# A change to a kernel

A Trainium2 kernel in raw Bass. Each change is traced through the code before it is run; then its result is given, and at the end why.

## The inputs

From the reference program:

~~~python
kernel_name = 'mk_gnn_resnorm_d2_gnn_r8_989f23'
~~~

The reference program's inputs, by name, type and shape:

~~~text
x: float32 [12500, 64]
src: int32 [400000]
dst: int32 [400000]
edge_attr_64: float32 [400000, 64]
L0_gnn_W1_l: float32 [64, 64]
L0_gnn_b1_l: float32 [64]
L0_gnn_W1_r: float32 [64, 64]
L0_gnn_W2_l: float32 [64, 64]
L0_gnn_b2_l: float32 [64]
L0_gnn_W2_r: float32 [64, 64]
L1_gnn_Wq: float32 [64, 64]
L1_gnn_bq: float32 [64]
L1_gnn_Wk: float32 [64, 64]
L1_gnn_bk: float32 [64]
L1_gnn_We: float32 [64, 64]
L1_gnn_be: float32 [64]
L1_gnn_Wv: float32 [64, 64]
L1_gnn_bv: float32 [64]
~~~

## The kernel

This version passes the check below. Parts that the changes do not touch are left out, as marked.

~~~python
from contextlib import ExitStack
import numpy as np
import concourse.bass as bass
from concourse import mybir
F32 = mybir.dt.float32
BF16 = mybir.dt.bfloat16
F16 = mybir.dt.float16
I32 = mybir.dt.int32
ALU = mybir.AluOpType
ACT = mybir.ActivationFunctionType
AX = mybir.AxisListType.X
ENG = mybir.EngineType
P = 128
D = 64
HEADS = 4
HD = D // HEADS
K = 5
SLOTS = 5
SPLIT = 3
ROW = SPLIT * D
PAIRS = -(-K // 2)
CH = 7
SUBS = 5
EE_A, EE_B = 3, 2
# ... lines 25 to 31 stand in the diff
NUMBERS = 4
PARTS = ((0, 3), (3, 5))
EPS = 1e-5
def program(nc, x, edges, dst, W1l, b1, W1r, W2l, b2, W2r, Wq, bq, Wk, bk, We, be, Wv, bv, edge_attr, out):
    N = x.shape[0]
    E = dst.shape[0]
    NB = -(-N // P)
# ... lines 39 to 41 left out
    G = E // GE
    TURNS = G // SLOTS
    BIG = TURNS // SUBS
    RING = SUBS * SLOTS
    CHUNKS = NB // CH
    WIDE = TURNS // 15 * 15
    ZEROED = NB // (BIG - 1)
    GC = TURNS
    GS = G - GC
    SUM_RING = SUBS * SUM_SLOTS
    ROWS = SUBS * W
    HALF = NB // 2
    assert G * GE == E and TURNS * SLOTS == G and CHUNKS * CH == NB and TURNS <= P and REST > 0
    assert NB <= P and G * (NB - 1) < 1 << 16 and BIG * SUBS == TURNS and (EE_A + EE_B) * TURNS == G and AHEAD <= SLOTS
    assert GS == BIG * SUM_RING and 2 * HALF == NB and HALF * W <= 512 and NB * W <= 1024 and ROWS <= P and W <= P
    assert GC * NB < 1 << 16 and NB <= 1 << 7
# ... lines 58 to 61 left out
    span_dram = nc.dram_tensor("span_dram", (4, TURNS, SLOTS), I32, kind="Internal").ap()
    with ExitStack() as ctx:
        def sb(name, shape, dt):
            return ctx.enter_context(nc.sbuf_tensor(name, shape, dt))
        def psum(name, shape, dt=F32):
            return ctx.enter_context(nc.psum_tensor(name, shape, dt))
# ... lines 68 to 72 left out
        node_q = sb("node_q", [P, NB, ROW], BF16)
# ... lines 74 to 76 left out
        counted_src = sb("counted_src", [P, GC * K], I32)
        kv = sb("kv", [P, SLOTS, K, 2 * D], F32)
        kv_space = kv[:].rearrange("p u k f -> p (u k f)")
        sum_rows = kv_space[:, 0:(SLOTS + 1) * K * (D + 1)].rearrange("p (u k f) -> p u k f", u=SLOTS + 1, k=K)
        tiles_a, tiles_b = ((end - first) * EE_A for first, end in PARTS)
        sums_space = node_q[:].rearrange("p b f -> p (b f)").bitcast(F32)
        at = EE_A * 2 * PAIRS * D
        attr = sums_space[:, 0:at].rearrange("p (i f) -> p i f", i=EE_A)
        edge_space = sb("edge_space", [P, max(tiles_b, SLOTS) * K * D], F32)
        ee_out = (sums_space[:, at:at + tiles_a * K * D].rearrange("p (i f) -> p i f", i=tiles_a),
                  edge_space[:, 0:tiles_b * K * D].rearrange("p (i f) -> p i f", i=tiles_b))
        at += tiles_a * K * D
        counts = sums_space[:, at:at + NB * ROWS].rearrange("p (b r) -> p b r", b=NB)
        many = sums_space[:, at:at + NB * W]
        many16 = sums_space[:, at + NB * W:at + 3 * NB * W // 2].bitcast(F16)
        assert at + NB * ROWS <= NB * ROW // 2
        ee_in = edge_space[:, 0:SLOTS * K * D].rearrange("p (u k f) -> p u k f", u=SLOTS, k=K)
        hot = sb("hot", [P, SLOTS, K, P], BF16)
        attention_space = sb("attention_space", [P, K * P // 2 + K * D], F32)
        kqe = attention_space[:, K * P // 2:].rearrange("p (k f) -> p k f", k=K)
        attrT = sb("attrT", [P, PAIRS, P], F32)
# ... lines 98 to 105 stand in the diff
        assert (SLOTS + 1) * K * (D + 1) + K * P <= SLOTS * K * 2 * D
# ... lines 107 to 113 stand in the diff
            assert spare_at[0] <= SLOTS * K * D
            part = late[:, spare_at[0] - count:spare_at[0]]
            return part if dt == F32 else part.bitcast(dt)
        place, pair, offset, beyond = (spare(SUBS * K) for _ in range(4))
        place_i, block_i, ring_src = (spare(SUBS * K, I32) for _ in range(3))
        outside = spare(2 * K).rearrange("p (m k) -> p m k", m=2)
        row_place = spare(3 * SUBS).rearrange("p (m s) -> p m s", m=3)
        row_node = spare(SUBS)
# ... lines 122 to 128 stand in the diff
        hot32_x = after_h[:, at:at + K * P].rearrange("p (k n) -> p k n", k=K)
        at += K * P
        hotT_x = after_h[:, at:at + K * P // 2].bitcast(BF16).rearrange("p (k n) -> p k n", k=K)
        at += K * P // 2
        q_block_x = after_h[:, at:at + ROW // 2].bitcast(BF16)
        at += ROW // 2
# ... lines 135 to 138 left out
        q_block = after_h[:, at:at + SLOTS * ROW // 2].bitcast(BF16).rearrange("p (u f) -> p u f", u=SLOTS)
        at += SLOTS * ROW // 2
        apart, apart_x = after_h[:, at:at + K * P], after_h[:, at + K * P:at + 2 * K * P]
        assert at + 2 * K * P <= NB * 2 * D
        squares = after_h[:, NB * D:].rearrange("p (b f) -> p b f", b=NB)
        stage = between[:, 0:CH * 2 * D].rearrange("p (i f) -> p i f", i=CH)
        stageT = between[:, CH * 2 * D:CH * 4 * D].rearrange("p (i f) -> p i f", i=CH)
        mid = between[:, CH * 4 * D:CH * 5 * D].rearrange("p (i f) -> p i f", i=CH)
        assert 2 * D == P and CH * 5 * D <= K * NB * W // 2
        total = sb("total", [P, 2, CH], F32)
        raw_queries = message[:].rearrange("p u k d -> p (u k d)")[:, 0:3 * CH * D].rearrange("p (a i f) -> p a i f", a=3, i=CH)
        assert 3 * CH <= SLOTS * K
# ... lines 151 to 155 left out
        base = sb("base", [P, NB], F32)
        opposite = sb("opposite", [P, NB], F32)
        unit = sb("unit", [P, 1], F32)
        assert 10 * D <= CH * 2 * D
# ... lines 160 to 172 left out
        span = sb("span", [TURNS, 5, SLOTS], I32)
        dst_all = node_h[0:TURNS].rearrange("p b f -> p (b f)").bitcast(I32)[:, 0:SLOTS * GE].rearrange(
# ... lines 175 to 177 left out
        at = 3 * (G + 1)
        irow = later[:, at:at + 4 * G].bitcast(I32).rearrange("p (m g) -> p m g", m=4)
        at += 4 * G
        before = later[:, at:at + G + 1].bitcast(I32)
        at += G + 1
        srow_s = later[:, at:at + 3 * (GS + 1)].rearrange("p (m g) -> p m g", m=3)
        at += 3 * (GS + 1)
        before_s = later[:, at:at + GS + 1].bitcast(I32)
        at += GS + 1
        crow = later[:, at:at + 8 * (GC + 1)].rearrange("p (m g) -> p m g", m=8)
        at += 8 * (GC + 1)
        crow_i = later[:, at:at + 2 * GC].bitcast(I32).rearrange("p (m g) -> p m g", m=2)
        at += 2 * GC
        window_row = later[:, at:at + 2 * GC].rearrange("p (m g) -> p m g", m=2)
        assert at + 2 * GC <= NB * 2 * D
        table = sb("table", [1, G + QUERIES + 8], I32)
        tables = attention_space[0:1].bitcast(I32)
        sum_table, counted_table = tables[:, 0:GS + 8], tables[:, GS + 8:GS + 8 + SUBS + GC]
        assert GS + 8 + SUBS + GC <= K * P // 2 + K * D
# ... lines 197 to 200 left out
        ps_q = psum("ps_q", [P, 512])
        ps_kv = psum("ps_kv", [P, 1024])
        ps_query = (ps_q, ps_kv[:, 512:1024], ps_e, ps_kv[:, 0:512], ps_sum)
        ps_node = [bank[:, K * D:(K + 1) * D] for bank in ps_query]
        assert len(ps_query) == SLOTS and QUERIES + 1 < SLOTS
        ps_main = [bank[:, half * (D + 1):(half + 1) * (D + 1)] for bank in (ps_sum, ps_q) for half in range(2)]
        ps_extra = ps_hot32[:, 0:D]
# ... lines 208 to 215 stand in the diff
        columns = ps_t[:, 896:1024]
        weight = ps_t[:, 0:K * HEADS]
        kq = ps_t[:, 64:64 + K * D].rearrange("p (k f) -> p k f", k=K)
        assert CH * P <= 896
        HALVES = ((0, 4), (4, CH))
        kvq_parts = [(0, 2, ps_kv[:, 0:512]), (2, 2, ps_kv[:, 512:1024]), (4, 2, ps_e[:]), (6, 1, ps_hot32[:])]
        assert sum(count for _, count, _ in kvq_parts) == CH
        def halves_of(banks):
            return [(first, end, bank[:, 0:(end - first) * P]) for (first, end), bank in zip(HALVES, banks)]
        one_banks = (halves_of((ps_t[:, 0:512], ps_sum[:])), halves_of((ps_kv[:, 0:512], ps_kv[:, 512:1024])))
        one_products = (ps_q, ps_e)
# ... lines 227 to 229 left out
        for c in range(-1, CHUNKS + 1):
            two_order += [("normed", c - 1, half) for half in range(2) if 0 <= c - 1]
            two_order += [("rows", c + 1, half) for half in range(2) if c + 1 < CHUNKS]
        def two_use(kind, c, half):
            at = two_order.index((kind, c, half))
# ... lines 235 to 255 left out
        def hold(engine):
            engine.nop(nofuse=True)
        class Pass:
            def __init__(self, name):
                self.got = [sem(f"{name}_got{u}") for u in range(SLOTS)]
                self.hot = sem(f"{name}_hot")
                self.summed = sem(f"{name}_summed")
                self.step = sem(f"{name}_step")
                self.added = sem(f"{name}_added")
                if name != "att":
                    self.x_hot, self.x_summed, self.x_added = (sem(f"{name}_x_{n}") for n in ("hot", "summed", "added"))
                    self.pair_hot, self.counted, self.copied = (sem(f"{name}_{n}") for n in ("pair_hot", "counted", "copied"))
                    self.rows, self.row_hot, self.row_summed = (sem(f"{name}_{n}") for n in ("rows", "row_hot", "row_summed"))
                    self.o_got, self.o_hot, self.o_summed, self.o_added, self.o_step = (
                        sem(f"{name}_o_{n}") for n in ("got", "hot", "summed", "added", "step"))
# ... lines 271 to 294 left out
        class Extra:
            def __init__(self):
                self.apart, self.hot_c = sem("x_apart"), sem("x_hot_c")
                self.query = sem("x_query")
                self.hot32, self.summed, self.added = sem("x_hot32"), sem("x_summed"), sem("x_added")
# ... lines 300 to 311 left out
        def counted_words(engine, turn, n):
            _, words = nc.values_load_multi_w_load_instructions(
                counted_table[0:1, bass.ds(turn + SUBS, n)],
                engines=[engine], min_val=0, max_val=2**31 - 1,
                skip_runtime_bounds_check_because="any word is one of the table's, which are not negative")
            return [((w >> 15) & 127, (w >> 8) & 127, (w >> 1) & 127, w & 1) for w in words]
        def sum_words(engine, turn, ahead, n):
            _, words = nc.values_load_multi_w_load_instructions(
                sum_table[0:1, bass.ds(turn * SUM_SLOTS + (BEHIND + 1 - ahead), n)],
                engines=[engine], min_val=0, max_val=2**31 - 1,
                skip_runtime_bounds_check_because="any word is one of the table's, which are not negative")
            return [(w & 65535, (w >> 16) & 127, w >> 23) for w in words]
        def group_words(engine, turn, ahead, n):
            _, words = nc.values_load_multi_w_load_instructions(
                table[0:1, bass.ds(turn * SLOTS + (QUERIES + 1 - ahead), n)],
                engines=[engine], min_val=0, max_val=2**31 - 1,
                skip_runtime_bounds_check_because="any word is one of the table's, which are not negative")
            return [(w & 65535, (w >> 16) & 127, w >> 23) for w in words]
# ... lines 330 to 341 stand in the diff
            return nc.s_assert_within(
                b, 0, NB - 1, skip_runtime_bounds_check_because="blocks come from destinations below N, by the table")
        def over_features(a):
            return a.rearrange("p (i o) -> p i o", o=1).to_broadcast([P, CH, D])
        @block.sync
        def _(sp):
            first_sources = PARTS[0][1] * SUM_SLOTS
            sp.dma_start(src_ids[:, 0:first_sources, :], edges_v[:, GC:GC + first_sources, 0:K]).then_inc(ids_in, 16)
            dst_v = dst.rearrange("(q r e) -> q r e", q=TURNS, r=SLOTS)
            for first, end in ((0, WIDE), (WIDE, TURNS)):
                sp.dma_start(dst_all[first:end], dst_v[first:end]).then_inc(dst_landed, 16)
            for i, w in enumerate((W1l, W1r, W2l, W2r, Wk, Wv, Wq, We, We)):
                sp.dma_start(w_in[:, i, :], w).then_inc(w_landed, 16)
            for i, b in enumerate((bk, bv, bq)):
                sp.dma_start(wkvq[D:D + 1, i * D:(i + 1) * D], b.rearrange("(o d) -> o d", o=1)).then_inc(w_landed, 16)
            sp.dma_start(be_row[:, 0, :], be.rearrange("(o d) -> o d", o=1)).then_inc(w_landed, 16)
            for i, b in enumerate((b1, b2)):
                sp.dma_start(bias[:, i, :], b.rearrange("(o d) -> o d", o=1).to_broadcast([P, D])).then_inc(w_landed, 16)
# ... lines 360 to 368 left out
            def load_destinations(first, count):
                sp.dma_start(dst_ids[:, bass.ds(first * K, count * K)].rearrange("p (g k) -> p g k", g=count),
                             edges_v[:, bass.ds(first, count), K:2 * K]).then_inc(dst_in, 16)
            def load_edges(ring):
                load_destinations(ring * SUM_RING + GC, SUM_RING)
# ... lines 374 to 378 left out
            def feed_sums(p, phase, first_e, per):
                def refill(j, T, ring, rings, following, sources):
# ... lines 381 to 384 left out
                    for part, (_, end) in enumerate(PARTS):
                        if j + 1 == end:
                            sp.wait_ge(p.summed, (T * SUBS + end) * SUM_SLOTS + FREE)
                            if sources:
                                load_sources(part, ring, 2 * (phase * BIG + rings) + part, SUM_SLOTS, GC)
# ... lines 390 to 392 left out
                with sp.Fori(0, BIG - 2) as T:
# ... lines 394 to 398 left out
                if not phase:
                    sp.wait_ge(dst_in, 16 * 3 * BIG)
                    sp.dma_start(dst_ids[:, G * K:].rearrange("p (g k) -> p g k", g=AHEAD), edges_v[:, 0:AHEAD, K:2 * K]).then_inc(dst_in, 16)
                for T in (BIG - 2, BIG - 1):
                    for j in range(SUBS):
                        refill(j, T, (T + 1) % BIG, T + 1, T * SUBS + j + 1 < TURNS, not (phase and T == BIG - 1))
                if phase:
                    for part in range(len(PARTS)):
                        load_sources(part, 0, 2 * (2 * BIG) + part, SLOTS, 0)
            def feed_attention(p):
                sp.wait_ge(d_kvq.stored, 16 * CHUNKS)
                def load_ids(g, u):
                    sp.dma_start(edge_ids[:, u, :], dst[bass.ds(g * GE, GE)].rearrange("(o e) -> o e", o=1).to_broadcast([P, GE])).then_inc(p.ids[u], 16)
# ... lines 412 to 428 left out
                sp.wait_ge(ee_stored, 16 * 2 * BIG * len(PARTS) + 16)
# ... lines 430 to 464 left out
        def _(pool):
# ... lines 466 to 479 left out
            def gather(p, through, phase, table_rows, into, width):
# ... lines 481 to 492 left out
                def ring(T, first_slots_free, slots):
                    for j in range(SUBS):
                        for part, (first, _) in enumerate(PARTS):
                            if j == first:
                                pool.wait_ge(ids_in, T * (16 * len(PARTS)) + 16 * (phase * BIG * len(PARTS) + part + 1))
                        for u in range(slots):
# ... lines 499 to 508 left out
                            for k in range(K):
                                row_gather(into[:, at % SLOTS, k, 0:width], src_ids[:, at, k:k + 1], p.got[at % SLOTS])
                if phase == 2:
                    with pool.Fori(0, BIG) as T:
                        ring(T, False, SLOTS)
                elif phase:
                    with pool.Fori(0, BIG) as T:
                        ring(T, False, SUM_SLOTS)
                else:
                    ring(0, True, SUM_SLOTS)
                    with pool.Fori(1, BIG) as T:
                        ring(T, False, SUM_SLOTS)
# ... lines 521 to 536 left out
            gather(sum_x, sum_x.summed, 0, x, sum_rows, D)
            pool.wait_ge(d_one.stored, 16 * CHUNKS)
            gather(sum_h, sum_h.summed, 1, h_rows, sum_rows, D)
# ... lines 540 to 549 left out
        def _(pe):
# ... lines 551 to 560 left out
            nc.tensor.matmul(ps_e[:, 0:2 * GC], srow[:, 0, 0:P], window_row.rearrange("p m g -> p (m g)"), start=True, stop=True).then_inc(windows_spread, 1)
            def sum_group(to, one_hots, u, done):
                for k in range(K):
                    mm = nc.tensor.matmul(to[:, 0:D + 1], one_hots[:, k, :], sum_rows[:, u, k, :],
                                          start=(k == 0), stop=(k == K - 1))
                mm.then_inc(done, 1)
# ... lines 567 to 572 left out
            def edge_products(e):
                pe.wait_ge(ee_copied, e + 2)
                nc.tensor.matmul(ps_e[:, 0:PAIRS * P], ones16[:], be_parts[:].rearrange("p i d -> p (i d)"), start=True, stop=False)
                for pair in range(PAIRS):
                    mm = nc.tensor.matmul(ps_e[:, pair * P:(pair + 1) * P], attrT[:, pair, :], we2[:],
                                          start=False, stop=(pair == PAIRS - 1))
                mm.then_inc(ee_made, 1)
            def sum_pairs(p, phase, first_e, per, nodes, width, rows_there, there):
                assert per < SUM_SLOTS
                def count_tile(T, s, k):
                    i = T * (SUBS * K) + (s * K + k)
# ... lines 584 to 590 stand in the diff
                                              start=(k == 0), stop=(k == K - 1))
                    mm.then_inc(p.counted, 1)
                def count_rows(T, first, end):
                    if first == 0:
                        pe.wait_ge(p.copied, T * SUBS + SUBS + 1)
                        pe.wait_ge(rows_there, there)
                    for b in range(first, end):
                        mm = nc.tensor.matmul(ps_rows[:, 0:width], counts[:, b, :], nodes[:, b, D:D + width],
# ... lines 599 to 609 stand in the diff
                    with pe.If(some):
                        pe.wait_ge(p.o_got, skipped * (16 * K) + 16 * K)
                        hold(pe)
                        with pe.Fori(0, NB) as b:
                            n = skipped * NB + b
                            pe.wait_ge(p.o_added, n + 1)
                            pe.wait_ge(p.o_hot, n + 1)
                            hold(pe)
                            sum_group(ps_further, sum_hot_x, SLOTS, p.o_summed)
                with pe.Fori(0, BIG) as T:
                    for j in range(SUBS):
                        t = T * SUBS + j
                        words = sum_words(ENG.PE, t, 0, SUM_SLOTS)
                        for u in range(SUM_SLOTS):
                            at = j * SUM_SLOTS + u
                            before, first, more = words[u]
                            g = t * SUM_SLOTS + u
                            pe.wait_ge(p.got[at % SLOTS], (T * (SUM_RING // SLOTS) + at // SLOTS) * (16 * K) + 16 * K)
# ... lines 628 to 633 stand in the diff
                                count_rows(T, *blocks_at[at])
                            with pe.If(more):
                                with pe.Fori(0, more) as i:
                                    n = before + i
                                    pe.wait_ge(p.x_added, n + 1)
                                    pe.wait_ge(p.x_hot, n + 1)
                                    hold(pe)
                                    sum_group(ps_further, sum_hot_x, at % SLOTS, p.x_summed)
                            if at in beyond_at:
                                sum_beyond(T, beyond_at[at])
                            if u in made_at[per]:
                                edge_products(t * per + (first_e + made_at[per].index(u)))
# ... lines 646 to 654 stand in the diff
                tp.then_inc(done, 1)
            def layer_one(d):
                def turn(c):
                    pe.wait_ge(d.meant, c + 1)
                    for half, (first, end, bank) in enumerate(one_banks[c % 2]):
# ... lines 660 to 662 left out
                def multiply(c):
                    to = one_products[c % 2]
# ... lines 665 to 667 left out
                    for i in range(CH):
                        mm = nc.tensor.matmul(to[:, i * D:(i + 1) * D], turned_rows[c % 2][:, i, :], w1[:], start=True, stop=True)
                    mm.then_inc(d.product, 1)
# ... lines 671 to 675 left out
            def layer_two(d, kvq):
                def turn(kind, c):
                    if kind == "rows":
# ... lines 679 to 681 left out
                    for half, (first, end) in enumerate(HALVES):
# ... lines 683 to 685 left out
                        if kind == "rows":
# ... lines 687 to 689 left out
                def multiply(c):
                    pe.wait_ge(d.copied, two_use("rows", c, 1)[0] + 1)
                    if c > 0:
                        pe.wait_ge(d.read, c)
                    for i in range(CH):
                        mm = nc.tensor.matmul(ps_q[:, i * D:(i + 1) * D], stageT[:, i, :], w2[:], start=True, stop=True)
                    mm.then_inc(d.product, 1)
                def keys_values_queries(c):
# ... lines 698 to 702 left out
                    for first, count, to in kvq_parts:
                        for i in range(count):
                            mm = nc.tensor.matmul(to[:, i * 3 * D:(i + 1) * 3 * D], stage[0:D + 1, first + i, :], wkvq[:],
                                                  start=True, stop=True)
                    mm.then_inc(kvq.product, 1)
                turn("rows", 0)
                for c in range(CHUNKS):
# ... lines 710 to 712 left out
                    if c + 1 < CHUNKS:
                        turn("rows", c + 1)
# ... lines 715 to 718 left out
            def query_rows(to, turned, block_rows):
                for k in range(K):
                    for s in range(SPLIT):
                        mm = nc.tensor.matmul(to[:, k * D:(k + 1) * D], turned[:, k, :], block_rows[:, s * D:(s + 1) * D],
                                              start=False, stop=False)
                return mm
            def queries(p, x, g, u, word):
# ... lines 726 to 734 left out
            def sum_messages(to, one_hots, messages):
                for k in range(K):
                    mm = nc.tensor.matmul(to, one_hots[:, k, :], messages[:, k, :], start=(k == 0), stop=(k == K - 1))
                return mm
            def extra_sums(x, word, u):
                before, first, more = word
                with pe.If(more):
                    with pe.Fori(0, more) as j:
                        pe.wait_ge(x.hot32, before + j + 1)
                        sum_messages(ps_extra, hot32_x, message[:, u]).then_inc(x.summed, 1)
            def attend(p, x):
                def turn(t, last):
                    words = group_words(ENG.PE, t, 1, SLOTS + QUERIES + 1)
# ... lines 748 to 756 left out
                words = group_words(ENG.PE, 0, 0, QUERIES)
# ... lines 758 to 764 left out
                sum_messages(ps_node[QUERIES], hot32[:, SLOTS - 1], message[:, SLOTS - 1]).then_inc(p.summed, 1)
# ... lines 766 to 774 left out
        def _(act):
# ... lines 776 to 796 left out
            def layer_two(d, kvq):
# ... lines 798 to 805 left out
                def keys_and_values(c):
                    act.wait_ge(kvq.product, c + 1)
                    for first, count, part in kvq_parts:
                        nc.scalar.copy(node_h[:, c * CH + first:c * CH + first + count, :],
                                       part[:, 0:count * 3 * D].rearrange("p (i f) -> p i f", i=count)[:, :, 0:2 * D]).then_inc(kvq.ready, 1)
# ... lines 811 to 823 left out
            def edge_tiles(p, first_e, per, parts_before):
                def copy_counts(T, s):
                    if s == 0:
                        act.wait_ge(p.rows, T + 1)
# ... lines 828 to 839 left out
                with act.Fori(0, BIG) as T:
                    for part, (first, end) in enumerate(PARTS):
                        for j in range(first, end):
                            for u in range(SUM_SLOTS):
# ... lines 844 to 847 left out
                                if u in made_at[per]:
                                    made = made_at[per].index(u)
# ... lines 850 to 866 left out
            def block_edges(apart, into, ids, b, done, count, ready):
                nc.scalar.activation(apart, ids, ACT.Square, bias=opposite[:, bass.ds(b, 1)]).then_inc(done, 1)
                act.wait_ge(done, count)
# ... lines 870 to 887 left out
            def weights(t, last):
                words = group_words(ENG.Activation, t, -(QUERIES + 1), SLOTS)
# ... lines 890 to 899 left out
            words = group_words(ENG.Activation, 0, 0, QUERIES + 1)
# ... lines 901 to 912 left out
        def _(dve):
            v = nc.vector
            class Steps:
                def __init__(self, s, base=0):
                    self.s, self.base, self.n = s, base, 0
                def link(self, ins):
                    ins.then_inc(self.s, 1)
                    self.n += 1
                    dve.wait_ge(self.s, self.base + self.n)
            st = Steps(setup)
            v.engine_nop().then_inc(att.scored, 1)
            v.engine_nop().then_inc(ee_stored, 16)
            for s in (ee_copied, ee_made, sum_x.x_added, sum_h.x_added):
                v.engine_nop().then_inc(s, 1)
            v.engine_nop().then_inc(extra.added, 1)
            v.engine_nop().then_inc(extra.query, 1)
            for p in (sum_x, sum_h):
                for _ in range(FREE):
                    v.engine_nop().then_inc(p.summed, 1)
                for _ in range(K):
                    v.engine_nop().then_inc(p.counted, 1)
                for one in (p.copied, p.rows, p.o_added):
                    v.engine_nop().then_inc(one, 1)
            for _ in range(SLOTS - 1):
                v.engine_nop().then_inc(att.message, 1)
# ... lines 938 to 976 left out
            v.engine_nop().then_inc(w_ready, 1)
# ... lines 978 to 990 left out
            v.tensor_copy(window_row[:, 0, :], irow[:, 2, 0:GC]).then_inc(windows_ready, 1)
            st.link(v.tensor_copy(srow_s[:, 1, 0:GS], irow[:, 0, GC:G]))
            st.link(v.tensor_tensor_scan(srow_s[:, 2, 1:GS + 1], srow[:, 0, 0:GS], srow_s[:, 1, 0:GS], 0.0, ALU.mult, ALU.add))
            st.link(v.tensor_copy(before_s, srow_s[:, 2, :]))
            v.tensor_copy(sum_table[:, GS + BEHIND + 1:GS + BEHIND + 2], before_s[:, GS:GS + 1])
            v.tensor_tensor(sum_table[:, BEHIND + 1:GS + BEHIND + 1], before_s[:, 0:GS], irow[:, 1, GC:G], ALU.bitwise_or)
            st.link(v.tensor_single_scalar(crow_i[:, 1, :], irow[:, 2, 0:GC], 7, ALU.arith_shift_right))
            v.tensor_copy(crow[:, 2, 0:GC], crow_i[:, 1, :])
            st.link(v.tensor_copy(crow[:, 0, 0:GC], irow[:, 3, 0:GC]))
            v.tensor_scalar(crow[:, 3, 0:GC], crow[:, 2, 0:GC], 1.0, float(NB - 1), ALU.add, ALU.min)
            st.link(v.tensor_tensor_scan(crow[:, 1, 1:GC + 1], srow[:, 0, 0:GC], crow[:, 0, 0:GC], 0.0, ALU.mult, ALU.add))
            st.link(v.scalar_tensor_tensor(crow[:, 4, 0:GC], crow[:, 1, 0:GC], float(1 << 15), crow[:, 0, 0:GC], ALU.mult, ALU.add))
            st.link(v.scalar_tensor_tensor(crow[:, 5, 0:GC], crow[:, 3, 0:GC], float(1 << 8), crow[:, 4, 0:GC], ALU.mult, ALU.add))
            st.link(v.scalar_tensor_tensor(crow[:, 6, 0:GC], crow[:, 2, 0:GC], 2.0, crow[:, 5, 0:GC], ALU.mult, ALU.add))
            v.tensor_copy(counted_table[:, SUBS:SUBS + GC], crow[:, 6, 0:GC])
            dve.wait_ge(windows_spread, 1)
            v.memset(window[:, :, 0:SUBS], 0.0)
            v.tensor_copy(window[:, :, SUBS:], ps_e[:, 0:2 * GC].rearrange("p (m g) -> p m g", m=2)).then_inc(table_ready, 1)
# ... lines 1009 to 1016 left out
            def one_hot(g, b, into):
                return v.scalar_tensor_tensor(into, dst_ids[:, bass.ds(g * K, K)].rearrange("p (k o) -> p k o", o=1).to_broadcast([P, K, P]),
                                              base[:, bass.ds(b, 1)], columns.rearrange("p (o n) -> p o n", o=1).to_broadcast([P, K, P]),
                                              ALU.subtract, ALU.is_equal)
            def add_rows(b, sums, nodes, count_edges):
                if count_edges:
                    v.tensor_tensor(degree[:, bass.ds(b, 1)], degree[:, bass.ds(b, 1)], sums[:, D:D + 1], ALU.add)
                return v.tensor_tensor(nodes[:, bass.ds(b, 1), 0:D], nodes[:, bass.ds(b, 1), 0:D],
                                       sums[:, 0:D].rearrange("p (o f) -> p o f", o=1), ALU.add)
            def sum_one_hots(g, b, into, ready):
                v.scalar_tensor_tensor(into, dst_ids[:, bass.ds((g + GC) * K, K)].rearrange("p (k o) -> p k o", o=1).to_broadcast([P, K, P]),
                                       base[:, bass.ds(b, 1)], sum_columns.rearrange("p (o n) -> p o n", o=1).to_broadcast([P, K, P]),
                                       ALU.subtract, ALU.is_equal).then_inc(ready, 1)
            def ring_numbers(p, T):
                s = Steps(p.number, T * NUMBERS)
                edges = bass.ds(T * (SUBS * K), SUBS * K)
                assert NUMBERS == 4
                first = window[:, 0, bass.ds(T * SUBS + SUBS, SUBS)].rearrange("p (s o) -> p s o", o=1).to_broadcast([P, SUBS, K])
# ... lines 1035 to 1044 left out
                hold(dve)
            def row_nodes(p, T, s):
                s.link(v.tensor_tensor(row_node, row_place[:, 0, :], window[:, 1, bass.ds(T * SUBS, SUBS)], ALU.add))
            def pair_hots(p, T, s, k):
                dve.wait_ge(p.counted, T * (SUBS * K) + (s * K + k + 1))
                at = s * K + k
                v.tensor_scalar(place_hot[:, k, :], sum_columns, place[:, at:at + 1], None, ALU.is_equal)
                v.tensor_scalar(pair_hot[:, k, :], numbers, pair[:, at:at + 1], None, ALU.is_equal).then_inc(p.pair_hot, 1)
            def beyond_window(p, T, s, nodes, count_edges):
                skipped, _, _, some = counted_words(ENG.DVE, T * SUBS + s, 1)[0]
                with dve.If(some):
# ... lines 1056 to 1059 left out
                    hold(dve)
                    with dve.Fori(0, NB) as b:
                        n = skipped * NB + b
                        v.scalar_tensor_tensor(sum_hot_x, outside[:, 1, :].rearrange("p (k o) -> p k o", o=1).to_broadcast([P, K, P]),
                                               base[:, bass.ds(b, 1)], sum_columns.rearrange("p (o n) -> p o n", o=1).to_broadcast([P, K, P]),
                                               ALU.subtract, ALU.is_equal).then_inc(p.o_hot, 1)
                        dve.wait_ge(p.o_summed, n + 1)
# ... lines 1067 to 1088 stand in the diff
                with dve.If(more):
                    with dve.Fori(0, more) as j:
                        n = before + j
                        b = block_at(first + j + 1)
                        sum_one_hots(g, b, sum_hot_x, p.x_hot)
                        dve.wait_ge(p.x_summed, n + 1)
                        add_rows(b, ps_further, nodes, count_edges).then_inc(p.x_added, 1)
                        dve.wait_ge(p.x_added, n + 2)
                        hold(dve)
            def add_two(p, words, at, n, nodes, count_edges):
                add_rows(block_at(words[0][1]), ps_main[at % 4], nodes, count_edges).then_inc(p.added, 1)
                dve.wait_ge(p.added, n)
                return add_rows(block_at(words[1][1]), ps_main[at % 4 + 1], nodes, count_edges)
            def sum_ring(p, T, nodes, count_edges):
                ring_numbers(p, T)
                for j in range(SUBS):
                    t = T * SUBS + j
                    words = sum_words(ENG.DVE, t, BEHIND + 1, SUM_SLOTS + 2 * BEHIND + 1)
# ... lines 1107 to 1133 stand in the diff
                for g, word in enumerate(sum_words(ENG.DVE, 0, 0, BEHIND)):
                    sum_one_hots(g, block_at(word[1]), sum_hot[g], p.hot)
                if destinations_follow:
                    attention_table()
                    with dve.Fori(0, BIG - 1) as T:
                        dve.wait_ge(dst_in, T * (16 * 3) + 16 * 6)
                        hold(dve)
                        v.tensor_copy(node_h[:, bass.ds(T * ZEROED, ZEROED), 0:D], zero[:].rearrange("p (b f) -> p b f", b=1).to_broadcast([P, ZEROED, D]))
                        sum_ring(p, T, nodes, count_edges)
                    v.memset(node_h[:, (BIG - 1) * ZEROED:NB, 0:D], 0.0)
                    dve.wait_ge(dst_in, 16 * 3 * BIG + 16)
                    sum_ring(p, BIG - 1, nodes, count_edges)
# ... lines 1146 to 1159 stand in the diff
            def centre(c, d):
                z = node_x[:, c * CH:(c + 1) * CH, D:2 * D]
                v.tensor_reduce(total[:, c % 2], z, AX, ALU.add).then_inc(d.totalled, 1)
                dve.wait_ge(d.totalled, c + 1)
                v.scalar_tensor_tensor(z, over_features(total[:, c % 2]), -1.0 / D, z, ALU.mult, ALU.add).then_inc(d.centred, 1)
# ... lines 1165 to 1183 left out
            for c in range(CHUNKS):
                h = node_h[:, c * CH:(c + 1) * CH, D:2 * D]
                dve.wait_ge(d_one.product, c + 1)
                v.tensor_tensor(h, products_in(one_products[c % 2]), bias[:, 0:1, :].to_broadcast([P, CH, D]), ALU.add).then_inc(d_one.read, 1)
# ... lines 1188 to 1190 left out
            st.link(v.tensor_tensor(xs, xs, bias[:, 1:2, :].to_broadcast([P, NB, D]), ALU.add))
            sum_pairs(sum_h, node_h, False, False)
            v.memset(stage[D:D + 1, :, :], 1.0).then_inc(d_kvq.meant, 1)
            def queries(c):
                if c >= 2:
                    dve.wait_ge(split_done, c - 1)
                for i, (first, count, part) in enumerate(kvq_parts):
                    dve.wait_ge(d_kvq.ready, len(kvq_parts) * c + i + 1)
                    read = v.tensor_scalar_mul(raw_queries[:, c % 2, first:first + count, :],
                                               part[:, 0:count * 3 * D].rearrange("p (i f) -> p i f", i=count)[:, :, 2 * D:], HD ** -0.5)
# ... lines 1201 to 1203 left out
            for c in range(CHUNKS):
                z = node_x[:, c * CH:(c + 1) * CH, D:2 * D]
                dve.wait_ge(d_two.product, c + 1)
                v.tensor_tensor(z, z, products_in(ps_q), ALU.add).then_inc(d_two.read, 1)
# ... lines 1208 to 1219 left out
            hold(dve)
# ... lines 1221 to 1229 left out
            def weigh(u, g):
                dve.wait_ge(p.weight, g + 1)
                v.tensor_tensor(
                    message[:, u].rearrange("p k (h f) -> p k h f", h=HEADS),
                    kv[:, u, :, D:2 * D].rearrange("p k (h f) -> p k h f", h=HEADS),
                    weight.rearrange("p (k h o) -> p k h o", k=K, o=1).to_broadcast([P, K, HEADS, HD]), ALU.mult).then_inc(p.message, 1)
            def add_sums(b, sums):
                nodes = node_x[:, bass.ds(block_at(b), 1), D:2 * D]
                return v.tensor_tensor(nodes, nodes, sums.rearrange("p (o f) -> p o f", o=1), ALU.add)
            def extra_sums(word, g):
                before, first, more = word
                with dve.If(more):
                    with dve.Fori(0, more) as j:
                        n = before + j
                        b = block_at(first + j + 1)
                        one_hot(nc.s_assert_within(g, 0, G - 1, skip_runtime_bounds_check_because="the table's first words are 0"), b, hot32_x).then_inc(x.hot32, 1)
                        dve.wait_ge(x.added, n + 1)
                        dve.wait_ge(x.summed, n + 1)
                        add_sums(b, ps_extra).then_inc(x.added, 1)
            def score_turn(t, last):
                words = group_words(ENG.DVE, t, QUERIES + 1, QUERIES + 1 + SLOTS + 1)
                for u in range(SLOTS):
# ... lines 1252 to 1262 left out
                    dve.wait_ge(x.added, words[u + QUERIES][0] + 1)
# ... lines 1264 to 1270 left out
            words = group_words(ENG.DVE, TURNS, QUERIES + 1, QUERIES + 2)
            dve.wait_ge(p.message, G + SLOTS)
            dve.wait_ge(x.added, words[QUERIES][0] + 1)
            dve.wait_ge(p.summed, 1)
            for i in range(QUERIES + 1):
                add_sums(words[i][1], ps_node[i]).then_inc(p.added, 1)
                dve.wait_ge(p.added, i + 1)
            extra_sums(words[QUERIES], G - 1)
            dve.wait_ge(x.added, words[QUERIES + 1][0] + 1)
# ... lines 1280 to 1289 left out
def kernel(**inputs):
# ... lines 1291 to 1301 left out
    for n, a in arrays.items():
        a = np.ascontiguousarray(a)
        feeds[f"in_{n}"] = a
        args.append(nc.dram_tensor(f"in_{n}", a.shape, mybir.dt.from_np(a.dtype), kind="ExternalInput").ap())
    shape = tuple(np.asarray(inputs["x"]).shape)
    args.append(nc.dram_tensor("out_0", shape, F32, kind="ExternalOutput").ap())
# ... lines 1308 to 1310 left out
~~~

## The check

Each version is built for the chip and then run in the instruction-level simulator with its race detector on. The run must end, and the outputs must be finite and agree with the reference within bounds. A version can fail by a data race, a semaphore race, a deadlock, NaN or inf, wrong values, a read of memory that it has not written, or a refusal by the build. The simulator fills memory that was never written with NaN and refuses most reads of bytes that still belong to an earlier tile. The race detector takes semaphore waits and drains, with what follows from them, as order. Queue order serves between TensorE's matmuls and transposes, except in the row-tile case below; on another engine it does not order a compute instruction's write after an earlier compute instruction's read, whatever the distance. It also counts as data races, when nothing orders them, two engines on one PSUM bank and 32-partition quadrant, reads included; two matmuls from different row tiles of one tiling mode into one bank and quadrant; and two Pool instructions in which different Q7 cores both read or both write the same 16 partitions, the cores being counted from each operand's start partition. A wait on an engine's compute instruction covers its earlier compute instructions. Most reads of SBUF or PSUM bytes last written under another tensor's name are refused, padding included.

## Change 1, to the kernel above

~~~diff
--- before.py
+++ after.py
@@ -25,7 +25,7 @@
 AHEAD = 2
 SUM_SLOTS = SLOTS - 1
 BEHIND = 2
-WINDOWS_SUMMED, WINDOWS_READ = 2, 4
+WINDOW_HOTS, WINDOWS_SUMMED = 1, (3, 7)
 FREE = SLOTS - 1
 QUERIES = 3
 W = 10
@@ -98,8 +98,8 @@
         score = sb("score", [P, K * HEADS], F32)
         clipped = sb("clipped", [P, K * HEADS], F32)
         message = sb("message", [P, SLOTS, K, D], F32)
-        def as_hots(tile, first):
-            return tile[:, first:first + K * P].rearrange("p (k n) -> p k n", k=K)
+        def as_hots(tile, first, count=K):
+            return tile[:, first:first + count * P].rearrange("p (k n) -> p k n", k=count)
         early, late = hot[:].rearrange("p u k n -> p (u k n)").bitcast(F32), message[:].rearrange("p u k d -> p (u k d)")
         sum_hot = (as_hots(early, 0), as_hots(early, K * P), as_hots(late, 0), as_hots(late, K * P))
         sum_hot_x = as_hots(kv_space, (SLOTS + 1) * K * (D + 1))
@@ -107,7 +107,6 @@
         place_hot = early[:, 2 * K * P:].bitcast(BF16).rearrange("p (k n) -> p k n", k=K)
         between = sb("between", [P, K * NB * W // 2], F32)
         pair_hot = between[:].bitcast(BF16).rearrange("p (k n) -> p k n", k=K)
-        row_hots = (as_hots(between, 0), as_hots(between, K * P))
         spare_at = [2 * K * P]
         def spare(count, dt=F32):
             spare_at[0] += count
@@ -122,7 +121,10 @@
         rows = spare(D + 1)
         at = EE_A * 2 * PAIRS * D + tiles_a * K * D + NB * ROWS
         window = sums_space[:, at:at + 2 * (SUBS + GC)].rearrange("p (m g) -> p m g", m=2)
-        assert at + 2 * (SUBS + GC) <= NB * ROW // 2
+        at += 2 * (SUBS + GC)
+        kv_at = (SLOTS + 1) * K * (D + 1) + K * P
+        row_hots = ((0, as_hots(kv_space, kv_at, SUBS - 1)), (SUBS - 1, as_hots(sums_space, at, 1)))
+        assert at + P <= NB * ROW // 2 and kv_at + (SUBS - 1) * P <= SLOTS * K * 2 * D and SUBS == K
         after_h = node_h[:].rearrange("p b f -> p (b f)")
         hot32 = after_h[:, 0:SLOTS * K * P].rearrange("p (u k n) -> p u k n", u=SLOTS, k=K)
         at = SLOTS * K * P
@@ -208,8 +210,9 @@
         ps_further = ps_hot32[:, 0:D + 1]
         ps_rows = ps_kv[0:ROWS, 0:D + 1]
         ps_counts = (ps_kv[:, 0:HALF * W], ps_kv[:, 512:512 + HALF * W])
-        ps_windows = (ps_kv[:, 0:SUBS * (D + 1)].rearrange("p (s f) -> p s f", s=SUBS),
-                      ps_kv[:, 512:512 + SUBS * (D + 1)].rearrange("p (s f) -> p s f", s=SUBS))
+        at = 2 * (D + 1)
+        ps_windows = ps_q[:, at:at + SUBS * (D + 1)].rearrange("p (s f) -> p s f", s=SUBS)
+        assert at + SUBS * (D + 1) <= 512
         numbers = ps_t[:, 512:1024].bitcast(F16)[:, 0:NB * W]
         sum_columns = numbers[:, 0:P]
         assert W * NB >= P
@@ -330,12 +333,12 @@
         tiles_at = {}
         for s in range(SUBS):
             for k in range(K):
-                tiles_at.setdefault(2 * s + WINDOWS_READ + (1 if k < 2 else 2), []).append((s, k))
-        copied_at = {2 * s + WINDOWS_READ + 3: s for s in range(SUBS)}
+                tiles_at.setdefault(2 * s + (2 if k < 2 else 3), []).append((s, k))
+        copied_at = {2 * s + 4: s for s in range(SUBS)}
         turned_at = {EE_A: (0, 1, 2), EE_B: (0, 2)}
         made_at = {EE_A: (1, 2, 3), EE_B: (2, 3)}
         beyond_at = {3 * s + SLOTS: s for s in range(SUBS)}
-        first_rows = 2 * SUBS + WINDOWS_READ + 2
+        first_rows = 2 * SUBS + 3
         spread = SUM_RING - first_rows
         blocks_at = {first_rows + i: (i * NB // spread, (i + 1) * NB // spread) for i in range(spread)}
         def block_at(b):
@@ -584,7 +587,7 @@
                     if k == 0:
                         pe.wait_ge(p.copied, T * SUBS + s + 1)
                         if s == 0:
-                            pe.wait_ge(p.step, T * (2 * SUBS) + 2 * SUBS)
+                            pe.wait_ge(p.row_hot, T * 2 + 1)
                     pe.wait_ge(p.pair_hot, i + 1)
                     for half, bank in enumerate(ps_counts):
                         mm = nc.tensor.matmul(bank, place_hot[:, k, :], pair_hot[:, k, half * HALF * W:(half + 1) * HALF * W],
@@ -599,11 +602,11 @@
                                               start=(b == 0), stop=(b == NB - 1))
                     if end == NB:
                         mm.then_inc(p.rows, 1)
-                def sum_windows(T):
-                    pe.wait_ge(p.row_hot, T + 1)
-                    for to, one_hots in zip(ps_windows, row_hots):
-                        for s in range(SUBS):
-                            mm = nc.tensor.matmul(to[:, s, 0:width], one_hots[0:ROWS, s, :], rows[0:ROWS, 0:width], start=True, stop=True)
+                def sum_windows(T, which):
+                    pe.wait_ge(p.row_hot, T * 2 + which + 1)
+                    for first, one_hots in row_hots:
+                        for s in range(one_hots.shape[1]):
+                            mm = nc.tensor.matmul(ps_windows[:, first + s, 0:width], one_hots[0:ROWS, s, :], rows[0:ROWS, 0:width], start=True, stop=True)
                     mm.then_inc(p.row_summed, 1)
                 def sum_beyond(T, s):
                     skipped, _, _, some = counted_words(ENG.PE, T * SUBS + s, 1)[0]
@@ -628,6 +631,8 @@
                             pe.wait_ge(p.hot, g + (1 if at % 2 else 2))
                             hold(pe)
                             sum_group(ps_main[at % 4], sum_hot[at % 4], at % SLOTS, p.summed)
+                            if at in WINDOWS_SUMMED:
+                                sum_windows(T, WINDOWS_SUMMED.index(at))
                             for s, k in tiles_at.get(at, []):
                                 count_tile(T, s, k)
                             if at in blocks_at:
@@ -646,9 +651,8 @@
                             if u in turned_at[per]:
                                 i = turned_at[per].index(u)
                                 turn_attr(i, t * per + (first_e + i), t * 16 + 16 * (phase * TURNS + 1))
-                            if at == WINDOWS_SUMMED:
-                                sum_windows(T)
-                sum_windows(BIG)
+                for which in range(2):
+                    sum_windows(BIG, which)
             def turn_blocks(nodes, c, first, end, bank, done, columns_of=slice(None)):
                 for i in range(first, end):
                     tp = nc.tensor.transpose(bank[:, (i - first) * P:(i - first + 1) * P], nodes[:, c * CH + i, columns_of], ident[:])
@@ -1067,22 +1071,27 @@
                         add_rows(b, ps_further, nodes, count_edges).then_inc(p.o_added, 1)
                         dve.wait_ge(p.o_added, n + 2)
                         hold(dve)
-            def window_hots(p, T, count_edges):
+            def copy_rows(p, T, count_edges):
                 width = D + 1 if count_edges else D
                 dve.wait_ge(p.rows, T + 1)
                 v.tensor_copy(rows[0:ROWS, 0:width], ps_rows[:, 0:width])
-                for i, one_hots in enumerate(row_hots):
-                    made = v.scalar_tensor_tensor(one_hots[0:ROWS], row_node[0:ROWS].rearrange("p (k o) -> p k o", o=1).to_broadcast([ROWS, SUBS, P]),
-                                                  base[0:ROWS, i:i + 1], sum_columns[0:ROWS].rearrange("p (o n) -> p o n", o=1).to_broadcast([ROWS, SUBS, P]),
+            def window_hots(p, which):
+                for first, one_hots in row_hots:
+                    count = one_hots.shape[1]
+                    made = v.scalar_tensor_tensor(one_hots[0:ROWS], row_node[0:ROWS, first:first + count].rearrange("p (k o) -> p k o", o=1).to_broadcast([ROWS, count, P]),
+                                                  base[0:ROWS, 1 - which:2 - which], sum_columns[0:ROWS].rearrange("p (o n) -> p o n", o=1).to_broadcast([ROWS, count, P]),
                                                   ALU.subtract, ALU.is_equal)
                 made.then_inc(p.row_hot, 1)
-            def add_windows(p, T, nodes, count_edges):
+            def add_windows(p, T, which, last_add, nodes, count_edges):
                 words = counted_words(ENG.DVE, T * SUBS - SUBS, SUBS)
-                dve.wait_ge(p.row_summed, T + 1)
-                s = Steps(p.step, T * (2 * SUBS))
-                for sums, which in zip(ps_windows, (2, 1)):
-                    for i in range(SUBS):
-                        s.link(add_rows(block_at(words[i][which]), sums[:, i, :], nodes, count_edges))
+                s = Steps(p.step, T * (2 * SUBS + 2) + which * (SUBS + 1))
+                s.link(last_add)
+                dve.wait_ge(p.row_summed, T * 2 + which + 1)
+                hold(dve)
+                for i in range(SUBS):
+                    s.link(add_rows(block_at(words[i][1 + which]), ps_windows[:, i, :], nodes, count_edges))
+                if which == 0:
+                    window_hots(p, 1)
                 hold(dve)
             def further(p, word, g, nodes, count_edges):
                 before, first, more = word
@@ -1107,27 +1116,22 @@
                     for u in range(SUM_SLOTS):
                         at = j * SUM_SLOTS + u
                         g = t * SUM_SLOTS + u
-                        if at >= BEHIND:
-                            dve.wait_ge(p.summed, g + (FREE + 1 - BEHIND))
-                            hold(dve)
-                            further(p, words[u + 1], g - BEHIND, nodes, count_edges)
+                        dve.wait_ge(p.summed, g + (FREE + 1 - BEHIND))
+                        hold(dve)
+                        further(p, words[u + 1], g - BEHIND, nodes, count_edges)
                         if at - BEHIND in beyond_at:
                             beyond_window(p, T, beyond_at[at - BEHIND], nodes, count_edges)
-                        if at == WINDOWS_READ:
-                            add_windows(p, T, nodes, count_edges)
-                            hold(dve)
                         if at % 2:
                             dve.wait_ge(p.hot, g + 1)
-                            add_two(p, words[u:u + 2], at - 3, T * (SUM_RING // 2) + at // 2 + 1, nodes, count_edges)
+                            added = add_two(p, words[u:u + 2], at - 3, T * (SUM_RING // 2) + at // 2 + 1, nodes, count_edges)
+                            if at - BEHIND in WINDOWS_SUMMED:
+                                add_windows(p, T, WINDOWS_SUMMED.index(at - BEHIND), added, nodes, count_edges)
                         sum_one_hots(g + BEHIND, block_at(words[u + 2 * BEHIND + 1][1]), sum_hot[(at + BEHIND) % 4], p.hot)
-                        if at == 0:
-                            window_hots(p, T, count_edges)
+                        if at == WINDOW_HOTS:
+                            copy_rows(p, T, count_edges)
+                            window_hots(p, 0)
                         for s, k in tiles_at.get(at + 1, []):
                             pair_hots(p, T, s, k)
-                for g, word in zip(range(SUM_RING - BEHIND, SUM_RING), words[SUM_SLOTS + 1:SUM_SLOTS + BEHIND + 1]):
-                    dve.wait_ge(p.summed, T * SUM_RING + (g + FREE + 1))
-                    hold(dve)
-                    further(p, word, T * SUM_RING + g, nodes, count_edges)
             def sum_pairs(p, nodes, count_edges, destinations_follow):
                 for sums in (*ps_main[2:], ps_rows):
                     v.memset(sums, 0.0)
@@ -1146,14 +1150,21 @@
                 else:
                     with dve.Fori(0, BIG) as T:
                         sum_ring(p, T, nodes, count_edges)
+                words = sum_words(ENG.DVE, TURNS, BEHIND + 1, BEHIND + 1)
+                for i in range(BEHIND):
+                    dve.wait_ge(p.summed, GS + (FREE + 1 - BEHIND) + i)
+                    hold(dve)
+                    further(p, words[i + 1], GS + i - BEHIND, nodes, count_edges)
+                dve.wait_ge(p.hot, GS + BEHIND)
+                added = add_two(p, words[1:], 2, GS // 2 + 1, nodes, count_edges)
                 s = Steps(p.number, BIG * NUMBERS)
                 row_nodes(p, BIG, s)
-                window_hots(p, BIG, count_edges)
-                words = sum_words(ENG.DVE, TURNS, BEHIND, BEHIND)
-                dve.wait_ge(p.hot, GS + BEHIND)
-                add_two(p, words, 2, GS // 2 + 1, nodes, count_edges).then_inc(p.added, 1)
-                dve.wait_ge(p.added, GS // 2 + 2)
-                add_windows(p, BIG, nodes, count_edges)
+                hold(dve)
+                copy_rows(p, BIG, count_edges)
+                window_hots(p, 0)
+                for which in range(2):
+                    add_windows(p, BIG, which, added, nodes, count_edges)
+                    added = v.engine_nop()
             def mean(c, d, nodes):
                 sums = nodes[:, c * CH:(c + 1) * CH, 0:D]
                 v.tensor_tensor(sums, sums, over_features(degree[:, c * CH:(c + 1) * CH]), ALU.mult).then_inc(d.meant, 1)
~~~

### Trace

1. Hunks in order.
 - Constants: `WINDOW_HOTS = 1`, `WINDOWS_SUMMED = (3, 7)` replace 2 and 4.
 - `as_hots` gains `count`.
 - `row_hots` leaves `between`; four one-hots go to `kv_space` and one to `sums_space` behind `window`.
 - `ps_windows` leaves the two `ps_kv` banks for `ps_q`, columns from 130.
 - `tiles_at`, `copied_at` and `first_rows` move earlier.
 - PE `count_tile` waits on `p.row_hot` instead of `p.step`.
 - PE `sum_windows(T, which)` runs twice a ring, after `sum_group` at 3 and 7.
 - DVE `window_hots` is split into `copy_rows` and `window_hots(which)`; `add_windows` takes `which` and `last_add`.
 - DVE `sum_ring`: the `at >= BEHIND` guard and the ring tail go; windows are added at 5 and 9.
 - `sum_pairs`: a new tail.

2. Space. `kv_at` = 6*5*65 + 640 = 2590, and 2590 + 4*128 = 3102 <= 5*5*128 = 3200. `sum_hot_x` ends at 2590 and `sum_rows` at 1950, so nothing overlaps there.
 For `sums_space`, NB is an even multiple of 7 with NB*10 <= 1024. The old assertion needs 4032 + 50*NB <= 96*NB, so NB = 98 and the limit is 9408 floats. The sum is 4032 + 4900 + 2*(5 + TURNS) + 128; with TURNS <= 128 it is at most 9326, which leaves at least 82 floats, 328 bytes. `ps_windows` ends at 130 + 325 = 455 <= 512. Space closes.

3. Do the split one-hots pair with the right block words? Before, bank 0 used `base` column 0 with word 2, and bank 1 used column 1 with word 1. Now `which` = 0 takes column `1 - which` = 1 with word `1 + which` = 1, and `which` = 1 takes column 0 with word 2. Each slot has its one-hot: slots 0 to 3 from the first part and slot 4 from the second. The values agree.

4. Step counts. `add_windows` bases `p.step` at `T * 12 + which * 6`, and links `last_add` plus five adds, six in all. T = 0 gives 0 to 6 and then 6 to 12; T = 1 starts at 12. `row_hot` rises by two a ring, matching `T * 2 + which + 1`; `row_summed` does likewise. The tail uses BIG for T and continues both. The counts close.

5. `count_tile`'s replaced wait. At T, tile (0, 0) runs at PE 2 and writes the `ps_kv` banks, where `ps_rows` lies. `copy_rows` reads `ps_rows` at DVE 1, and `window_hots(p, 0)` increments `row_hot` after it. A wait on an engine's compute instruction covers its earlier compute instructions, so `pe.wait_ge(p.row_hot, T * 2 + 1)` orders that read before the count matmuls. The windows no longer use `ps_kv`, so the lost `step` wait guards nothing there.

6. Can the tiles moved earlier deadlock? PE 2 needs `row_hot` from DVE 1 and `pair_hot` 1 and 2, made at DVE 1 through `tiles_at.get(at + 1)`. DVE 1 needs `rows`, given by `count_rows` at PE 19 of the previous ring, and summed >= g + 3 = 4, which the four initial increments satisfy at T = 0. DVE 3 makes tiles (1, 0) and (1, 1), needing counted >= 6 and 7, so tiles (0, 0) and (0, 1) from PE 2. No cycle appears in printed lines; ACT's copies are left out.

7. The removed guard. For T = 0, at = 0, `further` gets g - 2 = -2 under `dve.If(more)`. The word lies at a table offset below the first real word; the initialisation of those leading words is left out. The wait is 0 + 3, below the four initial increments, so it does not block.

8. `ps_q` is now shared by `ps_main[2]`, `ps_main[3]` (columns 0 to 129) and the windows. Can PE groups hurt each other? `sum_group` at 3 ends its chain before `sum_windows` starts, and each window matmul has `start=True, stop=True`. The Trainium skill's PSUM page says that the first flag clears written bits, not data, so the finished sums in columns 0 to 129 survive. No value damage between PE groups.

9. Does a later PE write to `ps_q` wait for DVE's window reads? PE 6 waits `p.hot >= g + 2`, so the one-hot for index 7, made at DVE 5 after `add_windows(…, 0, …)`. PE 7's `sum_windows` also needs `row_hot` T*2 + 2, made inside that `add_windows`. PE 10 needs the one-hot for 11, made at DVE 9 after the second `add_windows`. That direction is ordered.

10. The other direction: is DVE's `add_two` read of `ps_q` ordered with `sum_windows`? Take T = 0.
 - PE 3 issues `sum_group(ps_main[at % 4], …, p.summed)`, whose last matmul increments `summed`, and only then `sum_windows(T, 0)`. Its one wait is `row_hot >= 1`, met since DVE 1. Five matmuls into `ps_q` columns 130 to 454 follow at once, on all 128 output partitions.
 - DVE 5 waits `p.summed >= g + (FREE + 1 - BEHIND)` = 5 + 3 = 8. Four increments are initial, so 8 means that groups 0 to 3 are done. It does not include `sum_windows`, which comes after group 3's increment.
 - Index 3 is not in `beyond_at` {5, 8, 11, 14, 17}, so nothing comes between but a conditional `further`. `dve.wait_ge(p.hot, g + 1)` is DVE's own count.
 - `add_two(p, words[u:u + 2], at - 3, …)` with at - 3 = 2 reads `ps_main[2]` and `ps_main[3]`, both in `ps_q`.
 - Only afterwards does `add_windows` execute `dve.wait_ge(p.row_summed, T * 2 + which + 1)`.
 So PE writes and DVE reads one bank in all four quadrants, with no wait either way.

11. Could disjoint columns or an earlier wait excuse it? The Trainium skill's PSUM page states that different addresses in the same bank and quadrant still collide between two engines. PE does not wait for `add_two` either: the one-hot for 7, the next DVE signal after it, is needed only at PE 6. The same pair recurs at PE 7 against DVE 9: summed 12 covers groups 0 to 7, then `add_two` at 6 reads `ps_main[2]` and `ps_main[3]` while the second `sum_windows` runs.

12. The tail: `add_two(p, words[1:], 2, …)` comes before `window_hots(p, 0)`, and the tail's `sum_windows(BIG, 0)` waits for that `row_hot`, so it is ordered. The second tail window needs `window_hots(p, 1)`, made after the first window's linked reads. The fault sits in the ring only.

13. Weighing: space, pairing, counts and the late direction hold. The unordered `ps_q` access of step 10 occurs in the first ring of the first pass, on every schedule, since no semaphore links the two. The forecast is a PSUM bank conflict between PE's `sum_windows` and DVE's `add_two`, reported as a data race.

Verdict before the run: it fails with a data race (chance of passing: 4 in 100).

### Result

The version passed the check. It also gave the right result on a Trainium2 chip.

## Why change 1 passed

A near version failed with a data race:

~~~text
PsumBankConflict: PSUM bank conflict (core 0): PE WRITE(ps_q) and the earlier DVE READ(ps_q) both use PSUM bank 5, partitions 0-31, and nothing orders them: the earlier instruction is DVE instruction #4024 and engine PE is only synchronized with DVE instructions through #4022.
Prior Instruction I-14884 : DVE TensorTensor out=[dt.float32@node_x1_set:R[DVE_tmp_14889][[12642, 128], [1, 64]]] in=[dt.float32@node_x1_set:R[DVE_tmp_14889][[12642, 128], [1, 64]], dt.float32@ps_q_set:[[512, 128], [1, 64]]] op=AluOpType.add  update:S[sx_added]++1
[cut]
~~~

From that version to this one:

~~~diff
--- before.py
+++ after.py
@@ -1089,8 +1089,8 @@
                 dve.wait_ge(p.row_summed, T * 2 + which + 1)
                 hold(dve)
+                for i in range(SUBS):
+                    s.link(add_rows(block_at(words[i][1 + which]), ps_windows[:, i, :], nodes, count_edges))
                 if which == 0:
                     window_hots(p, 1)
-                for i in range(SUBS):
-                    s.link(add_rows(block_at(words[i][1 + which]), ps_windows[:, i, :], nodes, count_edges))
                 hold(dve)
             def further(p, word, g, nodes, count_edges):
@@ -1156,4 +1156,6 @@
                     hold(dve)
                     further(p, words[i + 1], GS + i - BEHIND, nodes, count_edges)
+                dve.wait_ge(p.hot, GS + BEHIND)
+                added = add_two(p, words[1:], 2, GS // 2 + 1, nodes, count_edges)
                 s = Steps(p.number, BIG * NUMBERS)
                 row_nodes(p, BIG, s)
@@ -1161,6 +1163,4 @@
                 copy_rows(p, BIG, count_edges)
                 window_hots(p, 0)
-                dve.wait_ge(p.hot, GS + BEHIND)
-                added = add_two(p, words[1:], 2, GS // 2 + 1, nodes, count_edges)
                 for which in range(2):
                     add_windows(p, BIG, which, added, nodes, count_edges)
~~~

The easiest place to break is `ps_q`, which now holds `ps_main[2]`, `ps_main[3]` and the windows. PE 3 issues `sum_windows(T, 0)` before its `count_tile` calls for (0, 2), (0, 3) and (0, 4). DVE 4 makes pair hots (1, 2) to (1, 4) and waits `p.counted` for 8, 9 and 10; less the K = 5 initial increments, those are these three tiles. The check states that a wait on an engine's compute instruction covers its earlier compute instructions, so the `add_two` at DVE 5 follows the window matmuls. DVE 8 waits for 18 to 20, tiles (2, 2) to (2, 4) of PE 7, which covers the second window likewise.

No tiles follow in the tail. There the order is `added = add_two(p, words[1:], 2, GS // 2 + 1, nodes, count_edges)` before `window_hots(p, 0)`. The near version had it after, so `row_hot` released `sum_windows(BIG, 0)` beside that read. The message's read updates `sx_added`, which fits `add_two`'s first add; #4022 is likely the end of `window_hots`.

The near version also put `window_hots(p, 1)` before the window adds. In the tail that would let the second window overwrite sums being read; not run separately.

The deciding rule, one bank and quadrant for two engines without order, is in the check, the message and the PSUM page.

The trace in hindsight. Step 10 is wrong: "So PE writes and DVE reads one bank in all four quadrants, with no wait either way." Of DVE's waits it looked only at those on `summed`, `hot` and `row_summed`, and assumed that nothing between DVE 3 and DVE 5 waits on PE. Step 6 had already worked the `counted` wait at DVE 3 (6 and 7, tiles of PE 2) but stopped one index short. `for s, k in tiles_at.get(at + 1, [])` at DVE 4 gives key 5, and `dve.wait_ge(p.counted, T * (SUBS * K) + (s * K + k + 1))` then reaches 10, a tile that PE 3 issues after `sum_windows`.

Step 11's recurrence at PE 7 and DVE 9 falls the same way, by the waits at DVE 8, and step 13 repeats the error. Step 11 also calls the one-hot for 7 the next DVE signal after `add_two`, but the `row_hot` increment of `window_hots(p, 1)`, inside `add_windows`, comes before it, as step 9 had said. Step 12 was right about the tail and names the order that the near version broke, but its last sentence, "The fault sits in the ring only", is false: the ring has no such fault. The space sum, the pairing and the step counts hold on recount.

To carry over. When matmuls move into a PSUM bank that another engine reads, list every wait of the reader up to that read, including those for other work that PE issues after the matmuls. Check the tail after the loop separately, since those waits may be absent there.
